# MetaFormer of normalised token mixers alternating with routed expert feed-forward layers

A Trainium2 kernel in raw Bass, and a series of changes to it. Each change is traced through the code, then its result is given.

The kernel keeps a batch of four 64-channel 16 by 16 images as a 128 by 512 tile and takes it through four token mixers, each followed by a layer of eight routed experts with Gelu. Each engine has one unrolled instruction stream, and the work is cut into two column chunks of 256 pixels. The tensor engine centres, averages, mixes and multiplies into eight PSUM banks. The scalar engine applies table functions, the vector engine normalises, routes and sums, and Pool prepares weights, splits activations into fp16 parts and adds expert terms. Named semaphores with running counts order every hand-over between engines, and the `Steps` helper orders dependent instructions on one engine; idle matmuls on `idle_work` only keep the tensor engine occupied.

## The inputs

The reference program's inputs, by name, type and shape:

~~~text
x: float32 [4, 64, 16, 16]
L0_conv_W: float32 [64, 64]
L0_conv_b: float32 [64]
L0_ffn_Wr: float32 [64, 8]
L0_ffn_br: float32 [8]
L0_ffn_W1: float32 [8, 64, 128]
L0_ffn_b1: float32 [8, 128]
L0_ffn_W2: float32 [8, 128, 64]
L0_ffn_b2: float32 [8, 64]
L0_ffn_gamma: float32 [64]
L0_ffn_beta: float32 [64]
L1_conv_w1: float32 [64, 64, 1, 1]
L1_conv_b1: float32 [64]
L1_conv_w3: float32 [64, 64, 3, 3]
L1_conv_b3: float32 [64]
L1_conv_w5: float32 [64, 64, 5, 5]
L1_conv_b5: float32 [64]
L1_conv_wq: float32 [32, 64, 1, 1]
L1_conv_bq: float32 [32]
L1_conv_wk: float32 [32, 64, 1, 1]
L1_conv_bk: float32 [32]
L1_conv_wv: float32 [64, 64, 1, 1]
L1_conv_bv: float32 [64]
L1_conv_sigma: float32 []
L1_conv_ca_w1: float32 [4, 64, 1, 1]
L1_conv_ca_w2: float32 [64, 4, 1, 1]
L1_conv_sa_w: float32 [1, 2, 7, 7]
L1_conv_tail_w: float32 [64, 128, 1, 1]
L1_conv_tail_b: float32 [64]
L1_ffn_Wg: float32 [64, 8]
L1_ffn_bg: float32 [8]
L1_ffn_W1: float32 [8, 64, 256]
L1_ffn_b1: float32 [8, 256]
L1_ffn_W2: float32 [8, 256, 64]
L1_ffn_b2: float32 [8, 64]
L2_conv_conv_w: float32 [64, 256]
L2_conv_gamma: float32 [64]
L2_conv_beta: float32 [64]
L2_ffn_gate_w: float32 [64, 8]
L2_ffn_gate_b: float32 [8]
L2_ffn_W1: float32 [8, 64, 128]
L2_ffn_b1: float32 [8, 128]
L2_ffn_W2: float32 [8, 128, 64]
L2_ffn_b2: float32 [8, 64]
L3_conv_Wk: float32 [64, 64]
L3_conv_bk: float32 [64]
L3_conv_Wq: float32 [64, 64]
L3_conv_bq: float32 [64]
L3_conv_Wv: float32 [64, 64]
L3_conv_bv: float32 [64]
L3_conv_Wr: float32 [64, 64]
L3_conv_br: float32 [64]
L3_conv_w_dw: float32 [64, 2]
L3_ffn_gate_w: float32 [64, 8]
L3_ffn_gate_b: float32 [8]
L3_ffn_W1: float32 [8, 64, 128]
L3_ffn_b1: float32 [8, 128]
L3_ffn_W2: float32 [8, 128, 64]
L3_ffn_b2: float32 [8, 64]
~~~

## The kernel

This version passes the check below. Parts that the changes do not touch are left out, as marked.

~~~python
import math
import numpy as np
import concourse.bass as bass
from concourse import mybir
from contextlib import ExitStack
BATCH, CH, SIDE = 4, 64, 16
PIX = SIDE * SIDE
HALVES, INNER = 2, BATCH // 2
PART = HALVES * CH
COLS = INNER * PIX
TILES = COLS // 128
EXPERTS, TOP_K = 8, 2
HIDDEN = [128, 256, 128, 128]
PAD_SIDE = SIDE + 4
TAPS = 25
LEVELS = 3
LN_EPS = [1e-6, 1e-5, 1e-5, 1e-6, 1e-5, 1e-6, 1e-5, 1e-6, 1e-5]
def pack_plan():
    plan = {
        "first": [("center", 128), ("average", 128), ("eps6", 1), ("eps5", 1), ("minus_one", 1), ("one", 1)],
        "l0": [("identity", 128), ("W", 128), ("b_row", 64), ("router", 16), ("router_b", 8), ("e_b1", 8),
               ("e_b2", 8), ("gamma", 1), ("beta", 1), ("rank", 64)],
# ... lines 23 to 39 left out
def metaformer(nc, a):
    F32, F16, BF16 = mybir.dt.float32, mybir.dt.float16, mybir.dt.bfloat16
    ALU, ACT, AX = mybir.AluOpType, mybir.ActivationFunctionType, mybir.AxisListType.X
    mm, tr = nc.tensor.matmul, nc.tensor.transpose
    act = nc.scalar.activation
    V, G = nc.vector, nc.gpsimd
    SPANS, WIDTHS = pack_plan()
    with ExitStack() as ctx:
        def sb(name, shape, dt=F32):
            return ctx.enter_context(nc.sbuf_tensor(name, shape, dt))
        def sem(name):
            return ctx.enter_context(nc.semaphore(name))
        both = [ctx.enter_context(nc.psum_tensor(f"banks{2 * i}{2 * i + 1}", [128, 1024], F32)) for i in range(2)]
        bank = [both[i // 2][:, (i % 2) * 512:(i % 2 + 1) * 512] for i in range(4)]
        bank += [ctx.enter_context(nc.psum_tensor(f"bank{i}", [128, 512], F32)) for i in range(4, 8)]
# ... lines 55 to 62 left out
        conv3 = sb("conv3", [128, 9 * CH])
        conv1 = sb("conv1", [128, CH])
        conv_hi = sb("conv_hi", [128, TAPS * CH], F16)
        conv_lo = sb("conv_lo", [128, TAPS * CH], F16)
        ca2 = sb("ca2", [8, 128])
        to_half = sb("to_half", [2, 128])
        select = sb("select", [48, EXPERTS * 128], BF16)
        toeplitz = sb("toeplitz", [128, 2 * 2 * PIX])
        gauss = sb("gauss", [128, 2 * 2 * PIX])
        squares = sb("squares", [PART, COLS])
        log_var = sb("log_var", [PART, COLS])
        rstd = sb("rstd", [PART, COLS])
        normed = 3 * [sb(f"normed{k}", [PART, COLS]) for k in range(3)]
        x = [x_in] + (3 * [sb(f"x{k}", [PART, COLS]) for k in range(3)])[:8]
        split_x = [sb(f"split_x{h}", [128, COLS], F16) for h in range(HALVES)]
        padded = [sb(f"padded{h}", [128, INNER * PAD_SIDE * PAD_SIDE], F16) for h in range(HALVES)]
        hidden = [sb(f"hidden{i}", [128, 2 * COLS]) for i in range(3)]
        idle_work = sb("idle_work", [128, 512], BF16)
        last_wide = sb("last_wide", [PART, COLS])
        rest = sb("rest", [PART, COLS])
        term = [sb(f"term{i}", [PART, COLS]) for i in range(3)]
        total = sb("total", [PART, COLS])
        def P(p, name):
            o, w = SPANS[p][name]
            return pack[p][:, o:o + w]
        def chunk(t, j):
            return t[:, j * PIX:(j + 1) * PIX]
        def tile(t, i):
            return t[:, i * 128:(i + 1) * 128]
# ... lines 92 to 105 left out
        S = {n: sem(n) for n in names}
        block = ctx.enter_context(nc.Block())
        @block.sync
        def _(sp):
            sp.dma_start(x_in[:, :], a["x"]).then_inc(S["x_loaded"], 16)
            sp.dma_start(pack["l0"][:, :], a["pack_l0"]).then_inc(S["l0_loaded"], 16)
            sp.dma_start(stage[0][:, :], a["w1_0"]).then_inc(S["w1_loaded0"], 16)
            sp.dma_start(w2[0][:, :], a["w2_0"]).then_inc(S["w2_loaded0"], 16)
            sp.dma_start(conv5[:, :], a["conv5"]).then_inc(S["conv_loaded"], 16)
            sp.dma_start(conv3[:, :], a["conv3"]).then_inc(S["conv_loaded"], 16)
            sp.dma_start(conv1[:, :], a["conv1"]).then_inc(S["conv_loaded"], 16)
            sp.dma_start(stage[1][:, :], a["w1_1"]).then_inc(S["w1_loaded1"], 16)
            sp.dma_start(w2[1][:, :], a["w2_1"]).then_inc(S["w2_loaded1"], 16)
            sp.dma_start(toeplitz[:, :], a["toeplitz"]).then_inc(S["toeplitz_loaded"], 16)
            sp.dma_start(pack["l2"][:, :], a["pack_l2"]).then_inc(S["l2_loaded"], 16)
            sp.dma_start(gauss[:, :], a["gauss"]).then_inc(S["gauss_loaded"], 16)
            for l in (2, 3):
                sp.dma_start(stage[l][:, :], a[f"w1_{l}"]).then_inc(S[f"w1_loaded{l}"], 16)
                sp.dma_start(w2[l][:, :], a[f"w2_{l}"]).then_inc(S[f"w2_loaded{l}"], 16)
            sp.dma_start(pack["l3"][:, :], a["pack_l3"]).then_inc(S["l3_loaded"], 16)
            for j in range(INNER):
                sp.wait_ge(S["x_ready"], 2 * 8 + j + 1 - 2)
                sp.dma_start(a["out"][:, j * PIX:(j + 1) * PIX], chunk(x[8], j)).then_inc(S["out_stored"], 16)
            sp.wait_ge(S["out_stored"], 32)
        mixer = [sb(f"mixer{i}", [128, COLS]) for i in range(6)]
        qnorm, lognorm, rnorm, unit, t_rows = mixer[0:5]
        O, QK, gated, cbam, ao_n, nonlocal_ = mixer
        upsampled, bn_in, bn_relu = mixer[0:3]
        ekey, query, qtok = mixer[0], mixer[1], mixer[2:6]
        usum = sb("usum", [128, INNER])
        ones = sb("ones", [128, 128])
        routed = sb("routed", [128, INNER * 16])
        l0 = {n: sb(f"l0_{n}", [128, 32]) for n in "logit shifted prob scaled shifted2 prob2 shifted3 exp3 picked".split()}
        l0_small = {n: sb(f"l0s_{n}", [128, 8]) for n in "peak sum inv load scale peak2 sum2 inv2 peak3 sum3 inv3".split()}
        l0_weight = sb("l0_weight", [128, INNER * EXPERTS])
        l0_b2s = sb("l0_b2s", [128, INNER])
# ... lines 142 to 152 left out
        R = [sb(f"R{h}", [96, COLS]) for h in range(2)]
        L = [sb(f"L{h}", [96, COLS]) for h in range(2)]
# ... lines 155 to 170 left out
        Z = sb("Z", [128, 8])
# ... lines 172 to 177 left out
        qs = sb("qs", [128, 24])
        ctx_bd = sb("ctx_bd", [128, 256])
        mix_bd = sb("mix_bd", [128, 256])
        att_exp = sb("att_exp", [128, 6 * 64])
        att_peak, att_bias, att_z, att_inv = (sb(f"att_{n}", [128, 6]) for n in "peak bias z inv".split())
        mix_sum = sb("mix_sum", [128, 128])
        wr_scaled = sb("wr_scaled", [128, 64])
        bias_out = sb("bias_out", [128, 1])
        SETUP = 8
        NE = EXPERTS
        def grid(ap):
            return ap.rearrange("p (y x) -> p y x", x=SIDE)
        pads = [padded[h][:, :].rearrange("p (b y x) -> p b y x", b=INNER, y=PAD_SIDE) for h in range(2)]
        def spread_to(ap, n):
            g = ap.shape[1]
            return ap.unsqueeze(2).broadcast_to([ap.shape[0], g, n])
        def repeat(ap, n):
            return ap.unsqueeze(1).broadcast_to([ap.shape[0], n, ap.shape[1]])
        def g8(ap):
            return ap.rearrange("p (g e) -> p g e", e=8)
        class Steps:
            def __init__(self, eng, name):
                self.eng, self.sem, self.n = eng, S[name], 0
            def mark(self, ins):
                ins.then_inc(self.sem, 1)
                self.n += 1
                return self.n
            def link(self, ins):
                self.mark(ins)
                self.eng.wait_ge(self.sem, self.n)
        def x_count(k, j):
            return 2 * (k - 1) + j + 1
        fc_of = [h // 128 for h in HIDDEN]
        unit_base = [sum(NE * fc_of[i] for i in range(l)) for l in range(4)]
        LN_FFN = [1, 4, 6, 8]
        TRANSPOSE_AT = 3
        SUM_ON_POOL = 5
        NORM_TAIL = [8, 7, 2, 4, 7, 4, 7, 7, 7]
        conv_ps, qk_ps, gate_ps = (bank[0], bank[2]), (bank[1], bank[6]), (bank[3], bank[2])
        tail_ps = (bank[3], bank[7])
        last_y = (bank[4 + (NE - 1) % 2], bank[0])
        @block.tensor
        def _(pe):
            def busy(n, out):
                cols = out.shape[-1]
                for _ in range(n):
                    mm(out, idle_work[:, 0:128], idle_work[:, 0:cols], start=True, stop=True)
            def center(k, j, src, ready):
                ready(j)
                mm(bank[4 + j][:, 0:PIX], P("first", "center"), chunk(src, j), start=True, stop=True)\
                    .then_inc(S["ln_centered"], 1)
            def average(k, j):
                pe.wait_ge(S["ln_squared"], 2 * k + j + 1)
                mm(bank[6 + j][:, 0:PIX], P("first", "average"), chunk(squares, j), start=True, stop=True)\
                    .then_inc(S["ln_variance"], 1)
            def averages(k):
                for j in range(INNER):
                    average(k, j)
                busy(NORM_TAIL[k], bank[0][:, :])
            def norm(k, src, ready):
                for j in range(INNER):
                    center(k, j, src, ready)
                averages(k)
            def x_ready(k):
                return lambda j: pe.wait_ge(S["x_ready"], x_count(k, j))
            def experts(l, k):
                fc, base = fc_of[l], unit_base[l]
                if l:
                    pe.wait_ge(S["ln_out"], 2 * k + 2)
                    pe.wait_ge(S[f"l{l}_loaded"], 16)
                    for i in range(TILES):
                        last = mm(bank[7][:, i * 16:(i + 1) * 16], tile(normed[k], i), P(f"l{l}", "router"),
                                  start=True, stop=True)
                    last.then_inc(S["route_logits"], 1)
                busy(1, bank[0][:, :])
                pe.wait_ge(S[f"w1_split{l}"], 2)
                pe.wait_ge(S[f"w2_loaded{l}"], 16)
                units = NE * fc
                def wide_at(e):
                    return max(TRANSPOSE_AT + (fc > 1) + 1 + e // 2, fc * (e - 1) + 1)
                def wide(e):
                    if e == 0:
                        pe.wait_ge(S["route_rows"], l)
                    if e >= 2:
# ... lines 262 to 314 left out
            for j in range(INNER):
                pe.wait_ge(S["l0_xn"], j + 1)
                for h in range(HALVES):
                    for m in range(2):
                        at = j * PIX + m * 128
                        last = mm(bank[2 * j + h][:, m * PIX:(m + 1) * PIX], unit[64 * h:64 * h + 64, at:at + 128],
                                  chunk(unit, j)[64 * h:64 * h + 64, :], start=True, stop=True)
                    last.then_inc(S["l0_sim"], 1)
            pe.wait_ge(S["l0_loaded"], 16)
            pe.wait_ge(S["ln_out"], 2)
            for i in range(TILES):
                last = mm(tile(bank[4], i), tile(normed[0], i), P("l0", "W"), start=True, stop=True)
            last.then_inc(S["l0_t"], 1)
            pe.wait_ge(S["l0_t_rows"], 1)
            for j in range(INNER):
                pe.wait_ge(S["l0_simsq"], 2 * j + 2)
                for m in range(2):
                    for h in range(HALVES):
                        at = (2 * j + m) * 128 + 64 * h
                        last = mm(bank[5 + j][64 * h:64 * h + 64, 0:PIX], t_rows[:, at:at + 64],
                                  sq_sim[:, (2 * j + h) * 512 + m * PIX:(2 * j + h) * 512 + (m + 1) * PIX],
                                  start=m == 0, stop=m == 1)
                last.then_inc(S["l0_mixed"], 1)
            norm(1, x[1], x_ready(1))
            pe.wait_ge(S["ones_set"], 1)
            pe.wait_ge(S["routed"], 2)
            mm(bank[7][:, 0:INNER * 16], ones[:, :], routed[:, :], start=True, stop=True).then_inc(S["route_logits0"], 1)
            experts(0, 1)
            norm(2, total, lambda j: pe.wait_ge(S["l0_term"], 2 * (NE - 1) + j + 1))
            for j in range(INNER):
                center(3, j, x[2], x_ready(2))
                average(3, j)
            busy(NORM_TAIL[3], bank[0][:, :])
            image = lambda ap: ap.rearrange("p (y x) -> p y x", x=SIDE)
            def queries_keys(j):
                pe.wait_ge(S["l1_loaded"], 16)
                pe.wait_ge(S["conv_out"], j + 1)
                for h in range(HALVES):
                    last = mm(qk_ps[j][64 * h:64 * h + 64, 0:PIX], P("l1", f"qk{h}"), chunk(O, j), start=True, stop=True)
                last.then_inc(S["qk_done"], 1)
            def channel_hidden(j):
# ... lines 356 to 359 left out
            def channel_gates(j):
                pe.wait_ge(S["small_loaded"], 64)
                pe.wait_ge(S["ca_r"], j + 1)
                mm(gate_ps[j][:, 0:1], ca2[0:8, :], ca_in[:, j:j + 1], start=True, stop=True).then_inc(S["ca_s"], 1)
# ... lines 364 to 396 left out
            def spatial_map(j):
                pe.wait_ge(S["sa_map"], j + 1)
                mm(gate_ps[j][:, 0:PIX], to_half[:, :], sa[:, 4 * PIX * j + 3 * PIX:4 * PIX * (j + 1)],
                   start=True, stop=True).then_inc(S["sa_bc"], 1)
# ... lines 401 to 414 left out
            def tail(j):
# ... lines 416 to 419 left out
                last.then_inc(S["tail"], 1)
            pe.wait_ge(S["conv_split"], 2)
            pe.wait_ge(S["borders_zero"], 2)
            for j in range(INNER):
# ... lines 424 to 478 left out
            pe.wait_ge(S["bn_stats"], 1)
            mm(bank[4][:, 0:2], P("l2", "pair_mean"), bn[:, 6:8], start=True, stop=True).then_inc(S["bn_ps"], 1)
            busy(11, bank[3][:, :])
            norm(6, x[5], x_ready(5))
            experts(2, 6)
            norm(7, x[6], x_ready(6))
            U = normed[7]
# ... lines 486 to 501 left out
            def to_tokens(b, src):
                for i in range(TILES):
                    last = tr(tile(bank[b], i), tile(src, i), P("l0", "identity"))
                last.then_inc(S["tok_ps"], 1)
# ... lines 506 to 548 left out
            for j in range(INNER):
                pe.wait_ge(S["mix_w"], 2 * j + 2)
                mm(bank[1 + j][:, 0:PIX], mix_bd[:, j * 128:(j + 1) * 128], chunk(query, j), start=True, stop=True)\
                    .then_inc(S["final_ps"], 1)
            norm(8, x[7], x_ready(7))
            experts(3, 8)
        @block.scalar
        def _(sc):
            sc.dma_start(pack["first"][:, :], a["pack_first"]).then_inc(S["first_loaded"], 16)
            nc.scalar.preload_act_table_set("natural_log_exp_and_others")
            st = Steps(sc, "act_chain")
            def square(k, j):
                sc.wait_ge(S["ln_centered"], 2 * k + j + 1)
                act(chunk(squares, j), bank[4 + j][:, 0:PIX], ACT.Square).then_inc(S["ln_squared"], 1)
            def inverse_deviation(k, j):
                sc.wait_ge(S["ln_variance"], 2 * k + j + 1)
                st.link(act(chunk(log_var, j), bank[6 + j][:, 0:PIX], ACT.Ln,
                            bias=P("first", "eps6" if LN_EPS[k] == 1e-6 else "eps5")))
                act(chunk(rstd, j), chunk(log_var, j), ACT.Exp, scale=-0.5).then_inc(S["ln_rstd"], 1)
            def norm(k):
                for j in range(INNER):
                    square(k, j)
                for j in range(INNER):
                    inverse_deviation(k, j)
            def split(k, l):
                for j in range(INNER):
                    sc.wait_ge(S["ln_out"], 2 * k + j + 1)
                    act(chunk(split_x[0], j)[0:64, :], chunk(normed[k], j)[0:64, :], ACT.Copy)\
                        .then_inc(S["split_hi0"], 1)
                nc.scalar.preload_act_table_set("gelu_and_others")
            def tanh_half(out, in_):
                return act(out, in_, ACT.Tanh, scale=0.5)
            def experts(l, between):
                fc, base = fc_of[l], unit_base[l]
                if l == 0:
                    between(-1)
                for u in range(NE * fc):
                    e, f = divmod(u, fc)
                    if u >= 3:
                        sc.wait_ge(S["moe_y"], base + u - 2)
                    by_halves = l and u == 0
                    for cut in (slice(0, 512), slice(512, 1024)) if by_halves else (slice(0, 1024),):
                        if by_halves and cut.start == 0:
                            sc.wait_ge(S["moe_half"], l)
                        else:
                            sc.wait_ge(S["moe_hidden"], base + u + 1)
                        last = act(hidden[u % 3][:, cut], both[u % 2][:, cut], ACT.Gelu,
                                   bias=P(f"l{l}", "e_b1")[:, e * fc + f:e * fc + f + 1])
                        if by_halves and cut.start == 0:
                            between(-1)
                    last.then_inc(S["moe_gelu"], 1)
                    between(u)
                    if u and u % fc == 0:
                        e = u // fc - 1
                        sc.wait_ge(S["moe_y"], base + u)
                        act(y_sb[e], bank[4 + e % 2][:, :], ACT.Identity, bias=P(f"l{l}", "e_b2")[:, e:e + 1])\
                            .then_inc(S["moe_y_sb"], 1)
                if l:
                    sc.wait_ge(S["moe_wide"], NE * l)
                    act(last_wide[:, :], bank[7][:, :], ACT.Copy).then_inc(S["last_wide"], 1)
                nc.scalar.preload_act_table_set("natural_log_exp_and_others")
            def route_exp(l):
                def step(u):
                    if u < 0:
                        sc.wait_ge(S["route_shift"], l)
                        tanh_half(rt["exp"][:, :], rt["shifted"][:, :]).then_inc(S["route_exp"], 1)
                return step
            sc.wait_ge(S["first_loaded"], 16)
            for j in range(INNER):
                square(0, j)
            for j in range(INNER):
                sc.wait_ge(S["l0_q"], j + 1)
                st.link(act(chunk(lognorm, j), chunk(qnorm, j), ACT.Ln, scale=float(CH << 10)))
                act(chunk(rnorm, j), chunk(lognorm, j), ACT.Exp, scale=-0.5).then_inc(S["l0_rn"], 1)
            for j in range(INNER):
                inverse_deviation(0, j)
            for i in range(BATCH):
                sc.wait_ge(S["l0_sim"], i + 1)
                act(relu_sim[:, i * 512:(i + 1) * 512], bank[i][:, :], ACT.Relu).then_inc(S["l0_relu"], 1)
            norm(1)
            for j in range(INNER):
                sc.wait_ge(S["ln_out"], 2 * 1 + j + 1)
                act(routed[:, j * 16:(j + 1) * 16], P("l0", "router"), ACT.Copy, scale=usum[:, j:j + 1])\
                    .then_inc(S["routed"], 1)
            split(1, 0)
            def image_routing(u):
                if u in (-1, 2, 3):
                    n = (-1, 2, 3).index(u)
                    sc.wait_ge(S["l0_exp_in"], n + 1)
                    a_in, a_out = (("shifted", "prob"), ("shifted2", "prob2"), ("shifted3", "exp3"))[n]
                    tanh_half(l0[a_out][:, :], l0[a_in][:, :]).then_inc(S["l0_exp"], 1)
            experts(0, image_routing)
            norm(2)
            square(3, 0)
            inverse_deviation(3, 0)
            square(3, 1)
            for j in range(INNER):
                if j:
                    inverse_deviation(3, 1)
                sc.wait_ge(S["ln_out"], 2 * 3 + j + 1)
                for h in range(HALVES):
                    act(pads[h][64 * h:64 * h + 64, j, 2:2 + SIDE, 2:2 + SIDE],
                        grid(chunk(normed[3], j)[64 * h:64 * h + 64, :]), ACT.Copy).then_inc(S["v_hi"], 1)
            sc.wait_ge(S["pool_setup"], SETUP)
            def similarities(j):
                sc.wait_ge(S["neg_scale"], 1)
                marks = []
                for i in (2 * j, 2 * j + 1):
                    sc.wait_ge(S["dist"], i + 1)
                    cut = slice(i * 512, (i + 1) * 512)
                    marks.append(st.mark(act(simil[:, cut], bank[4 + i][:, :], ACT.Exp, scale=neg_scale[:, 0:1])))
                for i in (2 * j, 2 * j + 1):
                    cut = slice(i * 512, (i + 1) * 512)
                    sc.wait_ge(st.sem, marks[i - 2 * j])
                    act(attn[:, cut], simil[:, cut], ACT.Exp, bias=P("first", "minus_one")).then_inc(S["attn"], 1)
            def gate_pixels(j):
                part = [sa[:, (4 * j + n) * PIX:(4 * j + n + 1) * PIX] for n in range(4)]
                sc.wait_ge(S["sa_cl"], j + 1)
                st.link(act(part[1], part[0], ACT.Exp, scale=-1.0))
                st.link(act(part[2], part[1], ACT.Ln, bias=P("first", "one")[0:2, :]))
                act(part[3], part[2], ACT.Exp, scale=-1.0).then_inc(S["sa_map"], 1)
            for j in range(INNER):
                sc.wait_ge(S["conv_done"], j + 1)
                act(chunk(O, j), conv_ps[j][:, 0:PIX], ACT.Identity, bias=conv_b[:, 0:1],
                    accum_out=stats[:, 2 * j:2 * j + 1]).then_inc(S["conv_out"], 1)
                sc.wait_ge(S["qk_done"], j + 1)
                act(chunk(QK, j), qk_ps[j][:, 0:PIX], ACT.Identity, bias=P("l1", "qk_b")).then_inc(S["qk_sb"], 1)
                sc.wait_ge(S["qk_sb"], j + 1)
                for h in range(HALVES):
                    act(chunk(R[h], j)[32:64, :], chunk(QK, j)[64 * h:64 * h + 32, :], ACT.Square)\
                        .then_inc(S["qk_sq"], 1)
                    act(chunk(L[h], j)[64:96, :], chunk(QK, j)[64 * h + 32:64 * h + 64, :], ACT.Square)\
                        .then_inc(S["qk_sq"], 1)
                    if h == 0:
                        sc.wait_ge(S["ca_cl"], j + 1)
                        act(ca[:, 4 * j + 1:4 * j + 2], ca[:, 4 * j:4 * j + 1], ACT.Exp, scale=-1.0)\
                            .then_inc(S["ca_e"], 1)
                similarities(j)
                gate_pixels(j)
            norm(4)
            split(4, 1)
            experts(1, route_exp(1))
            norm(5)
            sc.wait_ge(S["bn_var"], 1)
            st.link(act(bn[:, 12:13], bn[:, 11:12], ACT.Ln, bias=P("first", "eps5")))
            act(bn[:, 13:14], bn[:, 12:13], ACT.Exp, scale=-0.5).then_inc(S["bn_rstd"], 1)
            sc.wait_ge(S["bn_ab"], 2)
            act(chunk(bn_relu, 1), chunk(bn_in, 1), ACT.Relu, bias=bn[:, 16:17], scale=bn[:, 14:15])\
                .then_inc(S["bn_out"], 1)
            norm(6)
            split(6, 2)
            experts(2, route_exp(2))
            norm(7)
            sc.wait_ge(S["vtok_ps"], 1)
            act(tok["v"][:, :], bank[3][:, :], ACT.Copy).then_inc(S["vtok"], 1)
            for j in range(INNER):
                sc.wait_ge(S["field_bias"], 2)
                act(chunk(ekey, j), chunk(bank[0], j), ACT.Exp, bias=fbias[:, j:j + 1], accum_out=Z[:, j:j + 1])\
                    .then_inc(S["e_key"], 1)
            for j in range(INNER):
                act(chunk(elev[0], j), chunk(normed[7], j), ACT.Exp, bias=fbias[:, 2 + 3 * j:3 + 3 * j],
                    accum_out=Z[:, 2 + 3 * j:3 + 3 * j]).then_inc(S["e_lev"], 1)
            for j in range(INNER):
# ... lines 712 to 719 left out
            sc.wait_ge(S["q_in"], 1)
            act(qtok[2][:, :], qtok[1][:, :], ACT.Exp).then_inc(S["q_exp"], 1)
            for j in range(INNER):
                sc.wait_ge(S["att_in"], j + 1)
                for v in range(3):
                    c = 3 * j + v
                    act(att_exp[:, c * 64:(c + 1) * 64], bank[6 + j][:, v * 64:(v + 1) * 64], ACT.Exp,
                        scale=iZ[:, 2 + c:3 + c], bias=att_bias[:, c:c + 1], accum_out=att_z[:, c:c + 1])\
                        .then_inc(S["att_exp"], 1)
            sc.wait_ge(S["qc_ps"], 1)
            act(query[:, :], bank[1][:, :], ACT.Copy).then_inc(S["qc_sb"], 1)
            norm(8)
            split(8, 3)
            experts(3, route_exp(3))
        @block.vector
        def _(ve):
            st = Steps(ve, "dve_chain")
            TT, TS, STT = V.tensor_tensor, V.tensor_scalar, V.scalar_tensor_tensor
            def rmax(out, in_):
                return V.tensor_reduce(out, in_, AX, ALU.max)
            def rsum(out, in_):
                return V.tensor_reduce(out, in_, AX, ALU.add)
            def norm_chunk(k, j):
                ve.wait_ge(S["ln_rstd"], 2 * k + j + 1)
                TT(chunk(normed[k], j), bank[4 + j][:, 0:PIX], chunk(rstd, j), ALU.mult).then_inc(S["ln_out"], 1)
            def norm(k):
                for j in range(INNER):
                    norm_chunk(k, j)
            def split(k, l):
                for h in range(HALVES):
                    for j in range(INNER):
                        ve.wait_ge(S[f"split_hi{h}"], 2 * l + j + 1)
                        here, other = slice(64 * h, 64 * h + 64), slice(64 - 64 * h, 128 - 64 * h)
                        TT(chunk(split_x[h], j)[other, :], chunk(normed[k], j)[here, :], chunk(split_x[h], j)[here, :],
                           ALU.subtract).then_inc(S["split_lo"], 1)
# ... lines 755 to 761 left out
            def without_first(values, n):
                st.link(STT(rt["rest"][:, 0:n], rt["oh1"][:, 0:n], -3e38, values, ALU.mult, ALU.add))
                st.link(rmax(rs_["peak2"][:, 0:n // 8], g8(rt["rest"][:, 0:n])))
            def exp_of(t, n):
                st.link(TS(rt["less"][:, 0:n], t, -1.0, 1.0, ALU.mult, ALU.add))
                st.link(V.reciprocal(rt["inverse"][:, 0:n], rt["less"][:, 0:n]))
                st.link(STT(t, t, 1.0, rt["inverse"][:, 0:n], ALU.add, ALU.mult))
            def route(l):
# ... lines 770 to 803 left out
                ve.wait_ge(S["route_transposed"], l)
                V.tensor_copy(rows[:, :], bank[7][0:48, :].bitcast(BF16)[:, 0:COLS]).then_inc(S["route_rows"], 1)
            def experts(l):
                base, k, terms = unit_base[l] + NE * fc_of[l], NE * (l - 1), (NE - 1) * l
                for e in range(NE - 1):
                    ve.wait_ge(S["moe_wide"], k + e + 1)
                    ve.wait_ge(S["moe_y_sb"], (NE - 1) * l + e + 1)
                    if e >= 3 and e != SUM_ON_POOL:
                        ve.wait_ge(S["moe_total"], SUM_ON_POOL * (l - 1) + e - 2)
                    out = rest if e == SUM_ON_POOL else term[e % 3]
                    TT(out[:, :], y_sb[e], bank[6 + e % 2][:, :], ALU.mult).then_inc(S["moe_term"], 1)
                    if l == 1 and 1 <= e <= 4:
                        (weights_hi, weights_lo)[(e - 1) % 2](2 + (e - 1) // 2)
                ve.wait_ge(S["moe_total"], SUM_ON_POOL * l)
                ve.wait_ge(S["moe_term"], terms - 1)
                st.link(TT(rest[:, :], rest[:, :], total[:, :], ALU.add))
                ve.wait_ge(S["moe_term"], terms)
                st.mark(TT(rest[:, :], rest[:, :], term[(NE - 2) % 3][:, :], ALU.add))
                ve.wait_ge(S["last_wide"], l)
                for j in range(INNER):
                    if j == 0:
                        ve.wait_ge(S["moe_y_first"], l)
                    else:
                        ve.wait_ge(S["moe_y"], base)
                    st.link(STT(chunk(term[1], j), chunk(last_y[j], j), P(f"l{l}", "e_b2")[:, NE - 1:NE],
                                chunk(last_wide, j), ALU.add, ALU.mult))
                    TT(chunk(x[2 * l + 2], j), chunk(term[1], j), chunk(rest, j), ALU.add).then_inc(S["x_ready"], 1)
            V.memset(idle_work[:, :], 0.0).then_inc(S["idle_work_zero"], 1)
            def weights_hi(l):
                ve.wait_ge(S[f"w1_loaded{l}"], 16)
                V.tensor_copy(w1_hi[l][:, :], stage[l][:, :]).then_inc(S[f"w1_split{l}"], 1)
            def weights_lo(l):
                ve.wait_ge(S[f"w1_split{l}"], 1)
                TT(w1_lo[l][:, :], stage[l][:, :], w1_hi[l][:, :], ALU.subtract).then_inc(S[f"w1_split{l}"], 1)
            for j in range(INNER):
                ve.wait_ge(S["ln_variance"], j + 1)
                TS(chunk(qnorm, j), bank[6 + j][:, 0:PIX], 1e-16 / CH * LN_EPS[0], None, ALU.max).then_inc(S["l0_q"], 1)
            for j in range(INNER):
                ve.wait_ge(S["l0_rn"], j + 1)
                STT(chunk(unit, j), bank[4 + j][:, 0:PIX], 32.0, chunk(rnorm, j), ALU.mult, ALU.mult)\
                    .then_inc(S["l0_xn"], 1)
            norm(0)
            ve.wait_ge(S["l0_loaded"], 16)
            ve.wait_ge(S["l0_t"], 1)
            TT(t_rows[:, :].rearrange("p (g c) -> p g c", c=64), bank[4][:, :].rearrange("p (g c) -> p g c", c=64),
               repeat(P("l0", "b_row"), 8), ALU.add).then_inc(S["l0_t_rows"], 1)
            for i in range(BATCH):
                ve.wait_ge(S["l0_relu"], i + 1)
                cut = slice(i * 512, (i + 1) * 512)
# ... lines 853 to 858 left out
            for j in range(INNER):
                ve.wait_ge(S["ln_rstd"], 2 * 1 + j + 1)
                STT(chunk(normed[1], j), bank[4 + j][:, 0:PIX], 1.0, chunk(rstd, j), ALU.mult, ALU.mult,
                    accum_out=usum[:, j:j + 1]).then_inc(S["ln_out"], 1)
# ... lines 863 to 917 left out
            for e in range(NE):
# ... lines 919 to 923 left out
                for j in range(INNER):
                    if e:
                        ve.wait_ge(S["l0_term"], 2 * (e - 1) + j + 1)
                    STT(chunk(total, j), chunk(y, j), l0_weight[:, j * 8 + e:j * 8 + e + 1],
                        chunk(total if e else term[0], j), ALU.mult, ALU.add).then_inc(S["l0_term"], 1)
            x1b = st.mark(TS(x1_beta[:, :], x[1][:, :], P("l0", "beta"), None, ALU.add))
            ve.wait_ge(S["conv_split"], 1)
            TT(conv_lo[:, :], conv5[:, :], conv_hi[:, :], ALU.subtract).then_inc(S["conv_split"], 1)
            ve.wait_ge(st.sem, x1b)
            for j in range(INNER):
# ... lines 934 to 985 left out
            def gate_logits(j):
                ve.wait_ge(S["sa_ps"], j + 1)
                TS(sa[:, 4 * PIX * j:4 * PIX * j + PIX], gate_ps[j][0:2, 0:PIX], -80.0, None, ALU.max)\
                    .then_inc(S["sa_cl"], 1)
            def gate_both(j):
                ve.wait_ge(S["sa_bc"], j + 1)
                TT(chunk(cbam, j), gate_ps[j][:, 0:PIX], chunk(gated, j), ALU.mult).then_inc(S["cbam_done"], 1)
# ... lines 993 to 1000 left out
            def add_input(j):
                ve.wait_ge(S["tail"], j + 1)
                STT(chunk(x[3], j), tail_ps[j][:, 0:PIX], P("l1", "tail_b"), chunk(x[2], j), ALU.add, ALU.add)\
                    .then_inc(S["x_ready"], 1)
# ... lines 1005 to 1025 left out
            def scaled(j):
                ve.wait_ge(S["z_ps"], j + 1)
                return st.mark(TS(zp[:, j, :, 1:9], bank[1 + j][:, 0:64].rearrange("p (y x) -> p y x", x=8), 1.0 / 32,
                                  None, ALU.mult))
            def side_edges(j, after):
                ve.wait_ge(st.sem, after)
                st.mark(V.tensor_copy(zp[:, j, :, 0:1], zp[:, j, :, 1:2]))
                return st.mark(V.tensor_copy(zp[:, j, :, 9:10], zp[:, j, :, 8:9]))
# ... lines 1034 to 1046 left out
            def with_w0(j, after):
                ve.wait_ge(st.sem, after)
                return st.mark(TT(chunk(bn_in, j), chunk(bank[0], j), chunk(upsampled, j), ALU.add))
            def statistics(j, after):
                ve.wait_ge(st.sem, after)
                return st.mark(V.bn_stats(bn_parts[:, 6 * j:6 * j + 6], chunk(bn_in, j)))
# ... lines 1053 to 1067 left out
            ve.wait_ge(st.sem, at[1])
            V.bn_aggr(bn[:, 6:8], bn_parts[:, :]).then_inc(S["bn_stats"], 1)
            ve.wait_ge(S["bn_ps"], 1)
            ve.wait_ge(S["bn_stats"], 1)
            st.link(TT(bn[:, 10:11], bn[:, 6:7], bank[4][:, 0:1], ALU.subtract))
            STT(bn[:, 11:12], bn[:, 10:11], bn[:, 10:11], bank[4][:, 1:2], ALU.mult, ALU.add).then_inc(S["bn_var"], 1)
            st.link(TS(bn[:, 15:16], bank[4][:, 0:1], -1.0, None, ALU.mult))
            ve.wait_ge(S["l2_loaded"], 16)
            ve.wait_ge(S["bn_rstd"], 1)
            TT(bn[:, 14:15], bn[:, 13:14], P("l2", "gamma"), ALU.mult).then_inc(S["bn_ab"], 1)
            ve.wait_ge(S["bn_ab"], 1)
            STT(bn[:, 16:17], bn[:, 15:16], bn[:, 14:15], P("l2", "beta"), ALU.mult, ALU.add).then_inc(S["bn_ab"], 1)
            ve.wait_ge(S["bn_ab"], 2)
            st.link(TS(chunk(bn_relu, 0), chunk(bn_in, 0), bn[:, 14:15], bn[:, 16:17], ALU.mult, ALU.add))
            STT(chunk(x[5], 0), chunk(bn_relu, 0), 0.0, chunk(x[4], 0), ALU.max, ALU.add).then_inc(S["x_ready"], 1)
            ve.wait_ge(S["bn_out"], 1)
            TT(chunk(x[5], 1), chunk(bn_relu, 1), chunk(x[4], 1), ALU.add).then_inc(S["x_ready"], 1)
# ... lines 1085 to 1165 left out
        def _(po):
            po.dma_start(pack["l1"][:, :], a["pack_l1"]).then_inc(S["l1_loaded"], 16)
            po.dma_start(select[:, :], a["select"]).then_inc(S["small_loaded"], 16)
            po.dma_start(ident16[:, :], a["identity16"]).then_inc(S["small_loaded"], 16)
            po.dma_start(ca2[:, :], a["ca2"]).then_inc(S["small_loaded"], 16)
            po.dma_start(to_half[:, :], a["to_half"]).then_inc(S["small_loaded"], 16)
            setup = Steps(po, "pool_setup")
            G.memset(ones[:, :], 1.0).then_inc(S["ones_set"], 1)
            for h in range(HALVES):
                G.memset(padded[h][:, :], 0.0).then_inc(S["borders_zero"], 1)
                po.wait_ge(S["borders_zero"], h + 1)
            for h in range(HALVES):
                setup.link(G.memset(R[h][64:96, :], 1.0))
# ... lines 1179 to 1181 left out
            setup.link(G.memset(mix_bd[:, :], 0.0))
            po.wait_ge(S["l1_loaded"], 16)
            G.tensor_tensor(sig2[:, :], P("l1", "cb1"), P("l1", "cb3"), ALU.add).then_inc(S["pool_chain"], 1)
            po.wait_ge(S["pool_chain"], 1)
            setup.link(G.tensor_tensor(conv_b[:, :], sig2[:, :], P("l1", "cb5"), ALU.add))
            po.wait_ge(S["conv_loaded"], 48)
            taps = conv5[:, :].rearrange("p (y x o) -> p y x o", y=5, x=5)
            t3 = conv3[:, :].rearrange("p (y x o) -> p y x o", y=3, x=3)
            for y in range(3):
                G.tensor_tensor(taps[:, 1 + y, 1:4, :], taps[:, 1 + y, 1:4, :], t3[:, y, :, :], ALU.add)\
                    .then_inc(S["pool_chain"], 1)
            po.wait_ge(S["pool_chain"], 4)
            G.tensor_tensor(taps[:, 2, 2, :], taps[:, 2, 2, :], conv1[:, :], ALU.add).then_inc(S["pool_chain"], 1)
            po.wait_ge(S["pool_chain"], 5)
            G.tensor_copy(conv_hi[:, :], conv5[:, :]).then_inc(S["conv_split"], 1)
            w = [P("l2", f"w{i + 1}") for i in range(3)]
            part = [corner_part[:, i * 128:(i + 1) * 128] for i in range(3)]
            corner = [corner_w[:, i * 128:(i + 1) * 128] for i in range(4)]
            def corner_parts():
                po.wait_ge(S["l2_loaded"], 16)
                G.tensor_tensor(part[0], w[0], w[1], ALU.add).then_inc(S["corner_w"], 1)
                G.tensor_tensor(part[1], w[0], w[1], ALU.subtract).then_inc(S["corner_w"], 1)
                G.tensor_tensor(part[2], w[1], w[0], ALU.subtract).then_inc(S["corner_w"], 1)
            def corners_01():
                po.wait_ge(S["corner_w"], 3)
                G.tensor_tensor(corner[0], part[0], w[2], ALU.add).then_inc(S["corner_w"], 1)
                G.tensor_tensor(corner[1], part[1], w[2], ALU.subtract).then_inc(S["corner_w"], 1)
            def corners_23():
                G.tensor_tensor(corner[2], part[2], w[2], ALU.subtract).then_inc(S["corner_w"], 1)
                G.tensor_tensor(corner[3], w[2], part[0], ALU.subtract).then_inc(S["corner_w"], 1)
            def gated_recall():
                po.wait_ge(S["l3_loaded"], 16)
                G.tensor_tensor(bias_out[:, :], P("l3", "br"), P("l3", "dw0"), ALU.mult).then_inc(S["pool_setup"], 1)
                G.tensor_tensor(wr_scaled[:, :], P("l3", "wr"), P("l3", "dw0_row"), ALU.mult)\
                    .then_inc(S["pool_setup"], 1)
            def split(k, l):
                for j in range(INNER):
                    po.wait_ge(S["ln_out"], 2 * k + j + 1)
                    G.tensor_copy(chunk(split_x[1], j)[64:128, :], chunk(normed[k], j)[64:128, :])\
                        .then_inc(S["split_hi1"], 1)
            def accumulate(l, between=()):
                before = SUM_ON_POOL * (l - 1)
                for e in range(SUM_ON_POOL):
                    if e:
                        po.wait_ge(S["moe_total"], before + e)
                    po.wait_ge(S["moe_term"], (NE - 1) * (l - 1) + e + 1)
                    G.tensor_tensor(total[:, :], (total if e else x[2 * l + 1])[:, :], term[e % 3][:, :], ALU.add)\
                        .then_inc(S["moe_total"], 1)
                    for work in between[e:e + 1]:
                        work()
            po.wait_ge(S["conv_split"], 1)
            split(1, 0)
            split(4, 1)
            accumulate(1, (corner_parts, corners_01, corners_23, gated_recall))
            split(6, 2)
            accumulate(2)
            g64 = lambda t: t.rearrange("p (g c) -> p g c", c=64)
            po.wait_ge(S["q_max"], 1)
            G.tensor_tensor(g64(qtok[1][:, :]), g64(qtok[0][:, :]), spread_to(qs[:, 0:8], 64), ALU.subtract)\
                .then_inc(S["q_in"], 1)
            po.wait_ge(S["q_exp"], 1)
            po.wait_ge(S["q_inv"], 1)
            G.tensor_tensor(g64(qtok[3][:, :]), g64(qtok[2][:, :]), spread_to(qs[:, 16:24], 64), ALU.mult)\
                .then_inc(S["q_sb"], 1)
            split(8, 3)
            accumulate(3)
def _stacked_rows(m):
    return np.concatenate([m, m], axis=0)
# ... lines 1250 to 1255 left out
def _column(v):
    return _stacked_rows(v.reshape(-1, 1))
def _row(v):
    return np.tile(v.reshape(1, -1), (128, 1))
# ... lines 1260 to 1280 left out
def kernel(**inputs):
# ... lines 1282 to 1288 left out
    halves = np.tile(np.eye(64, dtype=np.float32), (2, 2)) * np.float32(0.5)
# ... lines 1290 to 1292 left out
    vals["l0"] = {"identity": eye, "W": _both_halves(v["L0_conv_W"].T), "b_row": _row(v["L0_conv_b"]),
                  "router": _both_halves(v["L0_ffn_Wr"]), "router_b": _row(v["L0_ffn_br"]),
                  "gamma": _column(v["L0_ffn_gamma"]), "beta": _column(v["L0_ffn_beta"]),
                  "rank": _row(np.tile(np.arange(8, 0, -1), 8))}
# ... lines 1297 to 1299 left out
    vals["l1"] = {"cb1": _column(v["L1_conv_b1"]), "cb3": _column(v["L1_conv_b3"]),
                  "cb5": _column(v["L1_conv_b5"]), "sigma": np.tile(v["L1_conv_sigma"].reshape(1, 1), (128, 1)),
# ... lines 1302 to 1352 left out
    for name, arr in arrays.items():
        arr = np.ascontiguousarray(arr)
        sent[f"in_{name}"] = arr
        aps[name] = nc.dram_tensor(f"in_{name}", arr.shape, mybir.dt.from_np(arr.dtype), kind="ExternalInput").ap()
    aps["out"] = nc.dram_tensor("out_x", (128, 512), mybir.dt.float32, kind="ExternalOutput").ap()
# ... lines 1358 to 1361 left out
~~~

## The check

Each version is built for the chip and then run in the instruction-level simulator with its race detector on. The run must end, and the outputs must be finite and agree with the reference within bounds. A version can fail by a data race (a PSUM bank conflict among them), a semaphore race, a deadlock, NaN or inf, wrong values, a read of memory that it has not written, or a refusal by the build. The simulator fills memory that was never written with NaN and refuses most reads of bytes that still belong to an earlier tile.

## Change 1, to the kernel above

~~~diff
--- before.py
+++ after.py
@@ -212,7 +212,7 @@
         LN_FFN = [1, 4, 6, 8]
         TRANSPOSE_AT = 3
         SUM_ON_POOL = 5
-        NORM_TAIL = [8, 7, 2, 4, 7, 4, 7, 7, 7]
+        NORM_TAIL = [5, 4, 4, 4, 4, 4, 4, 4, 4]
         conv_ps, qk_ps, gate_ps = (bank[0], bank[2]), (bank[1], bank[6]), (bank[3], bank[2])
         tail_ps = (bank[3], bank[7])
         last_y = (bank[4 + (NE - 1) % 2], bank[0])
@@ -249,7 +249,7 @@
                         last = mm(bank[7][:, i * 16:(i + 1) * 16], tile(normed[k], i), P(f"l{l}", "router"),
                                   start=True, stop=True)
                     last.then_inc(S["route_logits"], 1)
-                busy(1, bank[0][:, :])
+                busy(1 if l else 8, bank[0][:, :])
                 pe.wait_ge(S[f"w1_split{l}"], 2)
                 pe.wait_ge(S[f"w2_loaded{l}"], 16)
                 units = NE * fc
~~~

The counts in NORM_TAIL change, and experts issues eight idle matmuls into bank[0] for layer 0 where it issued one. Two things are to be checked: whether every read of bank[0] is ordered by a semaphore against the idle matmuls that overwrite it, and whether no access elsewhere depends on how long the NORM_TAIL matmuls keep the tensor engine occupied.

`busy` writes all 512 columns of `bank[0]` with `start=True`. Every entry of `NORM_TAIL` is at least 2 in both lists, so each place keeps its bytes and its position. A run follows `center(k, 1)`, which waits for that layer's input: `norm(2)` for `l0_term` at 16, `norm(6)` for `x_ready` at 10, after `bn_in` was read from `bank[0]`, and `norm(7)` for 12, after `last_y[1]` was. The eight matmuls of layer 0 follow `routed` at 2, which needs `ln_out` at 4, and the vector engine signals that after its waits on `l0_relu`. Later readers such as Gelu wait for matmuls issued afterwards, and the Trainium skill's TensorE page says matmuls complete in program order. The first place holds.

Idle matmuls carry no `then_inc`, so every count stays the same. `ln_variance` is signalled by `average`, ahead of the run. Pool enters `split(1, 0)` behind `po.wait_ge(S["conv_split"], 1)`, a count that holds however briefly `norm(1)` occupies the tensor engine. The idle matmuls only read `idle_work`. Order rests on counts, not on duration.

Verdict: it passes the check.

Result: the version passed the check.

## Change 2, to the kernel above

This one passes the check and is taken as given; a later change starts from it.

~~~diff
--- before.py
+++ after.py
@@ -618,7 +618,7 @@
                 square(0, j)
             for j in range(INNER):
                 sc.wait_ge(S["l0_q"], j + 1)
-                st.link(act(chunk(lognorm, j), chunk(qnorm, j), ACT.Ln, scale=float(CH << 10)))
+                st.link(act(chunk(lognorm, j), chunk(qnorm, j), ACT.Ln, scale=float(CH << 20)))
                 act(chunk(rnorm, j), chunk(lognorm, j), ACT.Exp, scale=-0.5).then_inc(S["l0_rn"], 1)
             for j in range(INNER):
                 inverse_deviation(0, j)
@@ -840,7 +840,7 @@
                 TS(chunk(qnorm, j), bank[6 + j][:, 0:PIX], 1e-16 / CH * LN_EPS[0], None, ALU.max).then_inc(S["l0_q"], 1)
             for j in range(INNER):
                 ve.wait_ge(S["l0_rn"], j + 1)
-                STT(chunk(unit, j), bank[4 + j][:, 0:PIX], 32.0, chunk(rnorm, j), ALU.mult, ALU.mult)\
+                STT(chunk(unit, j), bank[4 + j][:, 0:PIX], 1024.0, chunk(rnorm, j), ALU.mult, ALU.mult)\
                     .then_inc(S["l0_xn"], 1)
             norm(0)
             ve.wait_ge(S["l0_loaded"], 16)
~~~

## Change 3, to the kernel above

This one passes the check and is taken as given; a later change starts from it.

~~~diff
--- before.py
+++ after.py
@@ -70,7 +70,6 @@
         toeplitz = sb("toeplitz", [128, 2 * 2 * PIX])
         gauss = sb("gauss", [128, 2 * 2 * PIX])
         squares = sb("squares", [PART, COLS])
-        log_var = sb("log_var", [PART, COLS])
         rstd = sb("rstd", [PART, COLS])
         normed = 3 * [sb(f"normed{k}", [PART, COLS]) for k in range(3)]
         x = [x_in] + (3 * [sb(f"x{k}", [PART, COLS]) for k in range(3)])[:8]
@@ -128,7 +127,7 @@
                 sp.dma_start(a["out"][:, j * PIX:(j + 1) * PIX], chunk(x[8], j)).then_inc(S["out_stored"], 16)
             sp.wait_ge(S["out_stored"], 32)
         mixer = [sb(f"mixer{i}", [128, COLS]) for i in range(6)]
-        qnorm, lognorm, rnorm, unit, t_rows = mixer[0:5]
+        qnorm, rnorm, unit, t_rows = mixer[0:4]
         O, QK, gated, cbam, ao_n, nonlocal_ = mixer
         upsampled, bn_in, bn_relu = mixer[0:3]
         ekey, query, qtok = mixer[0], mixer[1], mixer[2:6]
@@ -184,6 +183,7 @@
         wr_scaled = sb("wr_scaled", [128, 64])
         bias_out = sb("bias_out", [128, 1])
         SETUP = 8
+        ROOTS, LOGS = "abs_reciprocal_sqrt_and_small", "natural_log_exp_and_others"
         NE = EXPERTS
         def grid(ap):
             return ap.rearrange("p (y x) -> p y x", x=SIDE)
@@ -325,6 +325,7 @@
             for i in range(TILES):
                 last = mm(tile(bank[4], i), tile(normed[0], i), P("l0", "W"), start=True, stop=True)
             last.then_inc(S["l0_t"], 1)
+            busy(9, bank[7][:, :])
             pe.wait_ge(S["l0_t_rows"], 1)
             for j in range(INNER):
                 pe.wait_ge(S["l0_simsq"], 2 * j + 2)
@@ -343,6 +344,7 @@
             norm(2, total, lambda j: pe.wait_ge(S["l0_term"], 2 * (NE - 1) + j + 1))
             for j in range(INNER):
                 center(3, j, x[2], x_ready(2))
+                busy(2, bank[0][:, :])
                 average(3, j)
             busy(NORM_TAIL[3], bank[0][:, :])
             image = lambda ap: ap.rearrange("p (y x) -> p y x", x=SIDE)
@@ -555,16 +557,15 @@
         @block.scalar
         def _(sc):
             sc.dma_start(pack["first"][:, :], a["pack_first"]).then_inc(S["first_loaded"], 16)
-            nc.scalar.preload_act_table_set("natural_log_exp_and_others")
+            nc.scalar.preload_act_table_set(ROOTS)
             st = Steps(sc, "act_chain")
             def square(k, j):
                 sc.wait_ge(S["ln_centered"], 2 * k + j + 1)
                 act(chunk(squares, j), bank[4 + j][:, 0:PIX], ACT.Square).then_inc(S["ln_squared"], 1)
             def inverse_deviation(k, j):
                 sc.wait_ge(S["ln_variance"], 2 * k + j + 1)
-                st.link(act(chunk(log_var, j), bank[6 + j][:, 0:PIX], ACT.Ln,
-                            bias=P("first", "eps6" if LN_EPS[k] == 1e-6 else "eps5")))
-                act(chunk(rstd, j), chunk(log_var, j), ACT.Exp, scale=-0.5).then_inc(S["ln_rstd"], 1)
+                act(chunk(rstd, j), bank[6 + j][:, 0:PIX], ACT.Abs_reciprocal_sqrt,
+                    bias=P("first", "eps6" if LN_EPS[k] == 1e-6 else "eps5")).then_inc(S["ln_rstd"], 1)
             def norm(k):
                 for j in range(INNER):
                     square(k, j)
@@ -606,7 +607,7 @@
                 if l:
                     sc.wait_ge(S["moe_wide"], NE * l)
                     act(last_wide[:, :], bank[7][:, :], ACT.Copy).then_inc(S["last_wide"], 1)
-                nc.scalar.preload_act_table_set("natural_log_exp_and_others")
+                nc.scalar.preload_act_table_set(ROOTS)
             def route_exp(l):
                 def step(u):
                     if u < 0:
@@ -618,8 +619,8 @@
                 square(0, j)
             for j in range(INNER):
                 sc.wait_ge(S["l0_q"], j + 1)
-                st.link(act(chunk(lognorm, j), chunk(qnorm, j), ACT.Ln, scale=float(CH << 10)))
-                act(chunk(rnorm, j), chunk(lognorm, j), ACT.Exp, scale=-0.5).then_inc(S["l0_rn"], 1)
+                act(chunk(rnorm, j), chunk(qnorm, j), ACT.Abs_reciprocal_sqrt, scale=float(CH << 10))\
+                    .then_inc(S["l0_rn"], 1)
             for j in range(INNER):
                 inverse_deviation(0, j)
             for i in range(BATCH):
@@ -632,8 +633,8 @@
                     .then_inc(S["routed"], 1)
             split(1, 0)
             def image_routing(u):
-                if u in (-1, 2, 3):
-                    n = (-1, 2, 3).index(u)
+                if u in (-1, 1, 3):
+                    n = (-1, 1, 3).index(u)
                     sc.wait_ge(S["l0_exp_in"], n + 1)
                     a_in, a_out = (("shifted", "prob"), ("shifted2", "prob2"), ("shifted3", "exp3"))[n]
                     tanh_half(l0[a_out][:, :], l0[a_in][:, :]).then_inc(S["l0_exp"], 1)
@@ -649,6 +650,7 @@
                 for h in range(HALVES):
                     act(pads[h][64 * h:64 * h + 64, j, 2:2 + SIDE, 2:2 + SIDE],
                         grid(chunk(normed[3], j)[64 * h:64 * h + 64, :]), ACT.Copy).then_inc(S["v_hi"], 1)
+            nc.scalar.preload_act_table_set(LOGS)
             sc.wait_ge(S["pool_setup"], SETUP)
             def similarities(j):
                 sc.wait_ge(S["neg_scale"], 1)
@@ -685,13 +687,13 @@
                             .then_inc(S["ca_e"], 1)
                 similarities(j)
                 gate_pixels(j)
+            nc.scalar.preload_act_table_set(ROOTS)
             norm(4)
             split(4, 1)
             experts(1, route_exp(1))
             norm(5)
             sc.wait_ge(S["bn_var"], 1)
-            st.link(act(bn[:, 12:13], bn[:, 11:12], ACT.Ln, bias=P("first", "eps5")))
-            act(bn[:, 13:14], bn[:, 12:13], ACT.Exp, scale=-0.5).then_inc(S["bn_rstd"], 1)
+            act(bn[:, 13:14], bn[:, 11:12], ACT.Abs_reciprocal_sqrt, bias=P("first", "eps5")).then_inc(S["bn_rstd"], 1)
             sc.wait_ge(S["bn_ab"], 2)
             act(chunk(bn_relu, 1), chunk(bn_in, 1), ACT.Relu, bias=bn[:, 16:17], scale=bn[:, 14:15])\
                 .then_inc(S["bn_out"], 1)
@@ -699,6 +701,7 @@
             split(6, 2)
             experts(2, route_exp(2))
             norm(7)
+            nc.scalar.preload_act_table_set(LOGS)
             sc.wait_ge(S["vtok_ps"], 1)
             act(tok["v"][:, :], bank[3][:, :], ACT.Copy).then_inc(S["vtok"], 1)
             for j in range(INNER):
@@ -728,6 +731,7 @@
                         .then_inc(S["att_exp"], 1)
             sc.wait_ge(S["qc_ps"], 1)
             act(query[:, :], bank[1][:, :], ACT.Copy).then_inc(S["qc_sb"], 1)
+            nc.scalar.preload_act_table_set(ROOTS)
             norm(8)
             split(8, 3)
             experts(3, route_exp(3))
~~~

## Change 4, on top of change 3

~~~diff
--- before.py
+++ after.py
@@ -70,6 +70,7 @@
         toeplitz = sb("toeplitz", [128, 2 * 2 * PIX])
         gauss = sb("gauss", [128, 2 * 2 * PIX])
         squares = sb("squares", [PART, COLS])
+        log_var = sb("log_var", [PART, COLS])
         rstd = sb("rstd", [PART, COLS])
         normed = 3 * [sb(f"normed{k}", [PART, COLS]) for k in range(3)]
         x = [x_in] + (3 * [sb(f"x{k}", [PART, COLS]) for k in range(3)])[:8]
@@ -325,7 +326,6 @@
             for i in range(TILES):
                 last = mm(tile(bank[4], i), tile(normed[0], i), P("l0", "W"), start=True, stop=True)
             last.then_inc(S["l0_t"], 1)
-            busy(9, bank[7][:, :])
             pe.wait_ge(S["l0_t_rows"], 1)
             for j in range(INNER):
                 pe.wait_ge(S["l0_simsq"], 2 * j + 2)
@@ -344,7 +344,6 @@
             norm(2, total, lambda j: pe.wait_ge(S["l0_term"], 2 * (NE - 1) + j + 1))
             for j in range(INNER):
                 center(3, j, x[2], x_ready(2))
-                busy(2, bank[0][:, :])
                 average(3, j)
             busy(NORM_TAIL[3], bank[0][:, :])
             image = lambda ap: ap.rearrange("p (y x) -> p y x", x=SIDE)
@@ -687,13 +686,13 @@
                             .then_inc(S["ca_e"], 1)
                 similarities(j)
                 gate_pixels(j)
-            nc.scalar.preload_act_table_set(ROOTS)
             norm(4)
             split(4, 1)
             experts(1, route_exp(1))
             norm(5)
             sc.wait_ge(S["bn_var"], 1)
-            act(bn[:, 13:14], bn[:, 11:12], ACT.Abs_reciprocal_sqrt, bias=P("first", "eps5")).then_inc(S["bn_rstd"], 1)
+            st.link(act(bn[:, 12:13], bn[:, 11:12], ACT.Ln, bias=P("first", "eps5")))
+            act(bn[:, 13:14], bn[:, 12:13], ACT.Exp, scale=-0.5).then_inc(S["bn_rstd"], 1)
             sc.wait_ge(S["bn_ab"], 2)
             act(chunk(bn_relu, 1), chunk(bn_in, 1), ACT.Relu, bias=bn[:, 16:17], scale=bn[:, 14:15])\
                 .then_inc(S["bn_out"], 1)
~~~

The batch norm's rstd returns to Ln and Exp, log_var is allocated again, and two idle-matmul runs and the ROOTS preload before norm(4) are removed. Two things are to be checked: whether norm(4)'s Abs_reciprocal_sqrt and the batch norm's Ln and Exp each run with a table set that holds them, and whether accesses to bank[7] and bank[0] stay ordered without the removed matmuls.

`LOGS` is preloaded before `similarities`, and `norm(4)` then runs `Abs_reciprocal_sqrt`. The same ScalarE page says that normally a compiler pass puts a table load before every activation that needs one, so the dropped preload costs no correctness. `experts(1, route_exp(1))` ends by preloading `ROOTS` for `norm(5)`. The batch norm's `Ln` and `Exp` get a load likewise, and `natural_log_exp_and_others` holds both. `st.link` makes the scalar engine wait for `bn[:, 12:13]` before `Exp` reads it, and `Exp` with `scale=-0.5` yields the same inverse root, with `bn_rstd` at 1.

`bank[7]` last held the variance of `norm(0)` for j = 1, read for `qnorm` and for `rstd`. Before the next writer, `average(1, 1)`, the tensor engine has waited for `l0_xn` at 2, which needs `l0_q` at 2, and for `ln_out` at 2, which needs `ln_rstd` at 2. Both reads are finished. Where the `bank[0]` run stood, `average(3, j)` itself waits for `ln_squared` at 7 and 8, and the next writer of `bank[0]`, `busy(NORM_TAIL[3], bank[0][:, :])`, stays behind that wait. The removed matmuls carried no `then_inc`, so every wait keeps its count.

Verdict: it passes the check.

Result: the version passed the check.

## Change 5, on top of change 2

~~~diff
--- before.py
+++ after.py
@@ -618,7 +618,7 @@
                 square(0, j)
             for j in range(INNER):
                 sc.wait_ge(S["l0_q"], j + 1)
-                st.link(act(chunk(lognorm, j), chunk(qnorm, j), ACT.Ln, scale=float(CH << 20)))
+                st.link(act(chunk(lognorm, j), chunk(qnorm, j), ACT.Ln, scale=float(CH << 10)))
                 act(chunk(rnorm, j), chunk(lognorm, j), ACT.Exp, scale=-0.5).then_inc(S["l0_rn"], 1)
             for j in range(INNER):
                 inverse_deviation(0, j)
~~~

The Ln scale behind rnorm returns from CH << 20 to CH << 10, while the multiplication into unit stays at 1024.0. Two things are to be checked: whether the 1024.0 in unit cancels the constant that the Ln scale leaves in rnorm, and whether the steps from unit through relu_sim and sq_sim to the mixed result receive the magnitude that they assume.

`float(CH << 10)` is 64 · 2^10, so `Ln` and then `Exp` with `scale=-0.5` leave `rnorm` at 1/32 of the inverse root of 64q, where 64q is the sum of squares over the 64 channels. The STT into `unit` multiplies by `1024.0`, and 1024/32 is 32. Each pixel's vector has length 32 where length 1 is meant, so the constant does not cancel.

The l0_sim matmuls multiply `unit` by `unit`, which makes every similarity 32 × 32 = 1024 times the cosine: a pixel against itself gives 1024. `ACT.Relu` passes that factor to `relu_sim`, and squaring such an entry raises it to 1,048,576. The mixing matmul into `bank[5 + j]` weighs `t_rows` by `sq_sim`, and `t_rows`, built from `normed[0]`, `W` and `b_row`, carries no opposite factor.

These magnitudes are finite in fp32 and every wait keeps its count, so nothing stops the run. The mixed term is too large by orders of magnitude, `x[1]` takes it in, and residual sums such as `x[3]` from `x[2]` carry it to the output.

Verdict: it gives wrong values.

Result: the version gave wrong values.

~~~text
output 0 (4, 64, 16, 16): relative error 3.635e+05 (under 2e-2 is asked for); farthest at (2, 36, 11, 12): -6856842.0 for -2.259849786758423
~~~
